# A change to a kernel

A Trainium2 kernel in raw Bass. Each change is traced through the code before it is run; then its result is given, and at the end why.

## The inputs

From the reference program:

~~~python
kernel_name = 'mk_perceiver_d1_seqx_r2_a02c39'
~~~

The reference program's inputs, by name, type and shape:

~~~text
x: float32 [32, 32, 512]
ctx_1024: float32 [32, 257, 512]
mask_BxS2_bf1: bool [32, 257]
L0_xattn_Wq: float32 [512, 512]
L0_xattn_bq: float32 [512]
L0_xattn_Wkv: float32 [512, 1024]
L0_xattn_bkv: float32 [1024]
L0_xattn_Wo: float32 [512, 512]
L0_xattn_bo: float32 [512]
L0_attn_c_attn_kernel: float32 [1536, 512]
L0_attn_c_attn_bias: float32 [1536]
L0_attn_c_proj_kernel: float32 [512, 512]
L0_attn_c_proj_bias: float32 [512]
L0_ffn_gate_w: float32 [8, 512]
L0_ffn_gate_b: float32 [8]
L0_ffn_expert_w: float32 [8, 512, 512]
L0_ffn_expert_b: float32 [8, 512]
~~~

## The kernel

This version passes the check below. Parts that the changes do not touch are left out, as marked.

~~~python
from contextlib import ExitStack
import numpy as np
import concourse.bass as bass
from concourse import mybir
F32 = mybir.dt.float32
F32R = mybir.dt.float32r
U8 = mybir.dt.uint8
U32 = mybir.dt.uint32
ALU = mybir.AluOpType
ACT = mybir.ActivationFunctionType
AX = mybir.AxisListType
P = 128
B, S, D, LK = 32, 32, 512, 257
H, HD = 16, 32
KC = D // P
G = H // 4
TILES = B * S // P
BT = P // S
NE = 8
LKP = LK + 1
EPS = 1e-5
X_SCALE = 64.0 ** -0.5
BLOW = 8.0
A_SCALE = float(np.float32(1.0) / np.sqrt(np.float32(HD)))
WQ, WK, WV, WO, AQ, AK, AV, AP_, E0 = range(9)
R_BQ, R_BV, R_BO, R_AQ, R_AK, R_AV, R_AP = range(7)
C_ID = 0
C_COSK = C_ID + P
C_SINK = C_COSK + LKP
C_COSQ = C_SINK + LKP
C_SINQ = C_COSQ + HD // 2
C_HMX = C_SINQ + HD // 2
C_HMS = C_HMX + 4
C_CAUSAL = C_HMS + 4
C_ALL = C_CAUSAL + S
# ... lines 36 to 53 left out
def perceiver(nc, x_in, ctx_in, ctx_last_in, mask_in, w_in, bias_in, bias_k_in, gate_w_in, gate_b_in,
              expert_b_in, const_in, out):
    with ExitStack() as top:
        def sem(name):
            return top.enter_context(nc.semaphore(name))
        def sbuf(stack, name, shape, dt=F32):
            return stack.enter_context(nc.sbuf_tensor(name, shape, dt))
        vlast_d = nc.dram_tensor("vlast_scratch", [B, D], F32, kind="Internal").ap()
# ... lines 62 to 64 left out
        whi = [sbuf(top, f"whi{i}", [P, KC, D], F32R) for i in range(4)]
        wlo = [sbuf(top, f"wlo{i}", [P, KC, D], F32R) for i in range(4)]
        wraw = [sbuf(top, f"wraw{i}", [P, KC, D]) for i in range(2)]
# ... lines 68 to 73 left out
        tick = sbuf(top, "tick", [1, G + 1])
        bank = [top.enter_context(nc.psum_tensor(f"bank{i}", [P, 512], F32)) for i in range(4)]
        quad = top.enter_context(nc.psum_tensor("quad", [P, 4, 512], F32))
        s_const, s_x, s_bias, s_maskin, s_clast, s_biask = (sem(n) for n in (
            "const_in", "x_in", "bias_in", "mask_in", "ctx_last_in", "bias_k_in"))
        s_wraw = [sem(f"weight_raw_in{i}") for i in range(2)]
        s_whi, s_wlo = sem("weight_hi_done"), sem("weight_lo_done")
        s_stats, s_mv, s_var, s_rstd, s_xn = (sem(n) for n in (
            "ln_stats_done", "ln_mv_done", "ln_var_done", "ln_rstd_done", "ln_xn_done"))
        def mm3(pe, psum, ahi, alo, bhi, blo, chunks=KC):
            for c in range(chunks):
                pe.matmul(psum, ahi(c), bhi(c), start=(c == 0), stop=False)
                pe.matmul(psum, ahi(c), blo(c), start=False, stop=False)
                last = pe.matmul(psum, alo(c), bhi(c), start=False, stop=(c == chunks - 1))
            return last
        def ln_dve_stats(dve, n, xt):
            dve.bn_stats(stats[:], xt).then_inc(s_stats, 1)
            dve.wait_ge(s_stats, n + 1)
            dve.memset(tick[:, G:G + 1], 0.0)
            dve.bn_aggr(mv[:], stats[:]).then_inc(s_mv, 1)
            dve.wait_ge(s_mv, n + 1)
            dve.tensor_scalar(vareps[:], mv[:, 1:2], EPS, None, ALU.add).then_inc(s_var, 1)
        def ln_pool(pool, n):
            pool.wait_ge(s_var, n + 1)
            pool.tensor_tensor(rstd[:], vareps[:], neghalf[:], ALU.pow).then_inc(s_rstd, 1)
        with ExitStack() as ph:
            def sb(name, shape, dt=F32):
                return sbuf(ph, name, shape, dt)
            maskb8 = sb("maskb8", [P, B, LK], U8)
            bias = sb("bias_cross", [P, R_AQ, D])
            bias_k = sb("bias_k", [P, 4])
# ... lines 105 to 131 left out
            ptp = quad[:, 1, :]
            extra = quad[:, 2, :]
            av = quad[:, 3, 0:P]
            s_zero = sem("zeroed")
            s_ctx = [sem(f"ctx_raw_in{i}") for i in range(2)]
            s_vx = [sem(f"v_extra_in{i}") for i in range(2)]
            (s_clhi, s_cllo, s_vl, s_vlsb, s_vlst, s_chi, s_clo, s_proj, s_kev, s_vev, s_kcos, s_ksin, s_kr, s_qbd,
# ... lines 139 to 152 left out
            @block.sync
            def _(sp):
                def weight(n):
                    if n >= 2:
                        sp.wait_ge(s_wlo, n - 1)
                    sp.dma_start(wraw[n % 2][:], w_in[n]).then_inc(s_wraw[n % 2], 16)
                def ctx(b, j):
                    sp.dma_start(craw[j % 2][:], ctx_in[b]).then_inc(s_ctx[j % 2], 16)
                def v_extra(b, j):
                    sp.dma_start(v[j % 2][0:1, 2, :], vlast_d[bass.ds(b, 1), :]).then_inc(s_vx[j % 2], 16)
                sp.dma_start(const[:], const_in).then_inc(s_const, 16)
                for t in range(TILES):
                    sp.dma_start(x[:, t, :], x_in[t * P:(t + 1) * P, :]).then_inc(s_x, 16)
                weight(WQ)
                weight(WK)
                sp.dma_start(bias[:], bias_in[0:R_AQ, :].partition_broadcast(P)).then_inc(s_bias, 16)
                sp.dma_start(bias_k[:], bias_k_in).then_inc(s_biask, 16)
                sp.dma_start(craw[1][:, :, 0:P], ctx_last_in).then_inc(s_clast, 16)
                ctx(0, 0)
                sp.dma_start(maskb8[:], mask_in.partition_broadcast(P)).then_inc(s_maskin, 16)
                weight(WV)
                weight(WO)
                sp.wait_ge(s_cllo, 1)
                ctx(1, 1)
                sp.wait_ge(s_vlsb, 1)
                sp.dma_start(vlast_d, xn[0:B, :]).then_inc(s_vlst, 16)
                sp.wait_ge(s_vlst, 16)
                sp.wait_ge(s_zero, 3)
                v_extra(0, 0)
                def step(t, j, last):
                    b = t * BT + j
                    if not (last and j == BT - 1):
                        if not (isinstance(t, int) and b == 0):
                            sp.wait_ge(s_av, b * G)
                        v_extra(b + 1, j + 1)
                    if not (last and j >= BT - 2):
                        sp.wait_ge(s_clo, b + 1)
                        ctx(b + 2, j)
                def body(t, last=False):
                    for j in range(BT):
                        step(t, j, last)
                body(0)
                weight(AQ)
                weight(AK)
                with sp.Fori(1, TILES - 1) as t:
                    body(t)
                body(TILES - 1, last=True)
                weight(AV)
                weight(AP_)
            @block.gpsimd
            def _(pool):
                pool.memset(neghalf[:], -0.5).then_inc(s_zero, 1)
                pool.memset(v[0][:, 2, :], 0.0).then_inc(s_zero, 1)
                pool.memset(v[1][:, 2, :], 0.0).then_inc(s_zero, 1)
                pool.memset(pr[:], 0.0).then_inc(s_zero, 1)
                pool.wait_ge(s_zero, 4)
                def k_sin(b):
                    pool.wait_ge(s_kev, (b + 1) * 4)
                    if not (isinstance(b, int) and b == 0):
                        pool.wait_ge(s_kr, b)
                    pool.tensor_tensor(ksin[:], kb[:], sink, ALU.mult).then_inc(s_ksin, 1)
                def q_blocks(b, t, j):
                    pool.wait_ge(s_qt, t + 1)
                    if not (isinstance(b, int) and b < 2):
                        pool.wait_ge(s_sc, (b - 1) * G)
                    q = qt[:, :, j * S:(j + 1) * S].unsqueeze(2).to_broadcast([P, G, 4, S])
                    pool.tensor_tensor(qbd[j % 2][:].rearrange("p g (h q) -> p g h q", h=4), q, hmx,
                                       ALU.mult).then_inc(s_qbd, 1)
                pool.wait_ge(s_const, 16)
                ln_pool(pool, 0)
                q_blocks(0, 0, 0)
                k_sin(0)
                def body(t, last=False):
                    for j in range(BT):
                        if not (last and j == BT - 1):
                            if j < BT - 1:
                                q_blocks(t * BT + j + 1, t, j + 1)
                            else:
                                q_blocks(t * BT + BT, t + 1, 0)
                            k_sin(t * BT + j + 1)
                        if j == 0 and not last:
                            ln_pool(pool, t + 1)
                body(0)
                with pool.Fori(1, TILES - 1) as t:
                    body(t)
                body(TILES - 1, last=True)
                ln_pool(pool, TILES)
            @block.scalar
            def _(act):
                def w_hi(n):
                    act.wait_ge(s_wraw[n % 2], 16 * (n // 2 + 1))
                    act.activation(whi[n % 4][:], wraw[n % 2][:], ACT.Copy).then_inc(s_whi, 1)
                def ctx_hi_at(t, j2):
                    b = t * BT + j2
                    act.wait_ge(s_ctx[j2 % 2], (t * 2 + j2 // 2 + 1) * 16)
                    if not (isinstance(b, int) and b < 2):
                        act.wait_ge(s_proj, (b - 1) * 6)
                    act.activation(chi[j2 % 2][:], craw[j2 % 2][:], ACT.Copy).then_inc(s_chi, 1)
                def k_evac(b, m):
                    act.wait_ge(s_proj, b * 6 + m + 1)
                    if m == 0 and not (isinstance(b, int) and b == 0):
                        act.wait_ge(s_kcos, b)
                        act.wait_ge(s_ksin, b)
                    act.activation(kb[:, m, :], proj[m % 3][:, 0:LKP], ACT.Identity,
                                   bias=bias_k[:, m:m + 1]).then_inc(s_kev, 1)
                def exp(b, g):
                    n = b * G + g
                    act.wait_ge(s_sm, n + 1)
                    if not (isinstance(b, int) and b == 0):
                        act.wait_ge(s_ptp, n - G + 1)
                    act.activation(pr[:, g, 0:LK], sm[g % 2][:], ACT.Exp, bias=nmax[:, g:g + 1], scale=-1.0,
                                   accum_out=rsum[:, g:g + 1]).then_inc(s_exp, 1)
# ... lines 265 to 270 left out
                def o_hi(b, t, j):
                    act.wait_ge(s_av, b * G + G)
                    if j == 0 and not (isinstance(t, int) and t == 0):
                        act.wait_ge(s_wo, t)
                    act.activation(othi[:, :, j * S:(j + 1) * S], av.rearrange("p (g q) -> p g q", g=G),
                                   ACT.Copy).then_inc(s_ohi, 1)
                def mask_bias(b, j):
                    if not (isinstance(b, int) and b < 2):
                        act.wait_ge(s_sm, (b - 1) * G)
                    act.activation(mb[j % 2][:], maskb8[:, b, :], ACT.Copy, bias=-3e38, scale=3e38).then_inc(s_mb, 1)
                def xt_hi(t):
                    act.wait_ge(s_xtp, t + 1)
                    if not (isinstance(t, int) and t == 0):
                        act.wait_ge(s_qmm, t)
                    act.activation(xthi[:], extra.rearrange("p (c n) -> p c n", c=KC), ACT.Copy).then_inc(s_xthi, 1)
                def qt_evac(t):
                    act.wait_ge(s_qtp, t + 1)
                    if not (isinstance(t, int) and t == 0):
                        act.wait_ge(s_qbd, t * BT)
                    act.activation(qt[:], extra.rearrange("p (g n) -> p g n", g=G), ACT.Copy).then_inc(s_qt, 1)
                act.wait_ge(s_const, 16)
                w_hi(WQ)
                w_hi(WK)
                xt_hi(0)
                act.wait_ge(s_clast, 16)
                act.activation(chi[1][:, :, 0:P], craw[1][:, :, 0:P], ACT.Copy).then_inc(s_clhi, 1)
                ctx_hi_at(0, 0)
                w_hi(WV)
                qt_evac(0)
                act.wait_ge(s_biask, 16)
                for m in range(4):
                    k_evac(0, m)
                w_hi(WO)
                act.wait_ge(s_maskin, 16)
                mask_bias(0, 0)
                act.wait_ge(s_vl, 1)
                ctx_hi_at(0, 1)
                act.wait_ge(s_zero, 4)
                def body(t, last=False):
                    for j in range(BT):
                        b = t * BT + j
                        more = not (last and j == BT - 1)
                        if more:
                            k_evac(b + 1, 0)
                        if j == 3 and not last:
                            qt_evac(t + 1)
                        if j == 1 and not last:
                            xt_hi(t + 1)
                        exp(b, 0)
                        if more:
                            k_evac(b + 1, 1)
                        exp(b, 1)
                        if more:
                            k_evac(b + 1, 2)
                        pt_evac(b, 0)
                        exp(b, 2)
                        if more:
                            k_evac(b + 1, 3)
                            mask_bias(b + 1, j + 1)
                        pt_evac(b, 1)
                        exp(b, 3)
                        if not (last and j >= BT - 2):
                            ctx_hi_at(t, j + 2)
                        pt_evac(b, 2)
                        pt_evac(b, 3)
                        o_hi(b, t, j)
                        if last and j == 0:
                            act.wait_ge(s_qmm, TILES)
                            w_hi(AQ)
                        if last and j == 2:
                            act.wait_ge(s_proj, B * 6)
                            w_hi(AK)
                            w_hi(AV)
                body(0)
                with act.Fori(1, TILES - 1) as t:
                    body(t)
                body(TILES - 1, last=True)
            @block.vector
            def _(dve):
                def w_lo(n):
                    dve.wait_ge(s_whi, n + 1)
                    dve.tensor_tensor(wlo[n % 4][:], wraw[n % 2][:], whi[n % 4][:].bitcast(F32),
                                      ALU.subtract).then_inc(s_wlo, 1)
                def ctx_lo(b, j):
                    dve.wait_ge(s_chi, b + 1)
                    dve.tensor_tensor(clo[j % 2][:], craw[j % 2][:], chi[j % 2][:].bitcast(F32),
                                      ALU.subtract).then_inc(s_clo, 1)
                def ln(t, xt):
                    ln_dve_stats(dve, t, xt)
                    dve.wait_ge(s_rstd, t + 1)
                    if not (isinstance(t, int) and t == 0):
                        dve.wait_ge(s_xtp, t)
                    dve.tensor_scalar(xn[:], xt, mv[:, 0:1], rstd[:, 0:1], ALU.subtract,
                                      ALU.mult).then_inc(s_xn, 1)
                def xt_lo(t):
                    dve.wait_ge(s_xthi, t + 1)
                    dve.tensor_tensor(xtlo[:], extra.rearrange("p (c n) -> p c n", c=KC), xthi[:].bitcast(F32),
                                      ALU.subtract).then_inc(s_xtlo, 1)
                def q_rope(t):
                    dve.wait_ge(s_qmm, t + 1)
                    if not (isinstance(t, int) and t == 0):
                        dve.wait_ge(s_qtp, t)
                    dve.tensor_tensor(qb[:], extra, bias[:, R_BQ, :], ALU.add).then_inc(s_qb, 1)
                    dve.wait_ge(s_qb, t + 1)
                    qv = qb[:].rearrange("p (a i) -> p a i", i=16)
                    dve.tensor_tensor(qcos[:].rearrange("p (a i) -> p a i", i=16), qv, cosq, ALU.mult)
                    dve.tensor_tensor(qsin[:].rearrange("p (a i) -> p a i", i=16), qv, sinq,
                                      ALU.mult).then_inc(s_qcos, 1)
                    dve.wait_ge(s_qcos, t + 1)
                    ev, od = slice(0, D // 2), slice(D // 2, D)
                    dve.tensor_tensor(qr[:, :, 0:64], qcos[:, ev].rearrange("p (g n) -> p g n", g=G),
                                      qsin[:, od].rearrange("p (g n) -> p g n", g=G), ALU.subtract)
                    dve.tensor_tensor(qr[:, :, 64:128], qsin[:, ev].rearrange("p (g n) -> p g n", g=G),
                                      qcos[:, od].rearrange("p (g n) -> p g n", g=G), ALU.add).then_inc(s_qr, 1)
                def k_cos(b):
                    dve.wait_ge(s_kev, (b + 1) * 4)
                    dve.tensor_tensor(kcos[:], kb[:], cosk, ALU.mult).then_inc(s_kcos, 1)
# ... lines 388 to 398 left out
                def v_evac(b, j, c):
                    dve.wait_ge(s_proj, b * 6 + 4 + c + 1)
                    if c == 0 and not (isinstance(b, int) and b < 2):
                        dve.wait_ge(s_av, (b - 1) * G)
                    dve.tensor_tensor(v[j % 2][:, c, :], proj[(4 + c) % 3][:], bias[:, R_BV, :],
                                      ALU.add).then_inc(s_vev, 1)
# ... lines 405 to 421 left out
                def o_lo(b, j):
                    dve.wait_ge(s_ohi, b + 1)
                    dve.tensor_tensor(otlo[:, :, j * S:(j + 1) * S], av.rearrange("p (g q) -> p g q", g=G),
                                      othi[:, :, j * S:(j + 1) * S].bitcast(F32), ALU.subtract).then_inc(s_olo, 1)
                def add_out(t):
                    dve.wait_ge(s_wo, t + 1)
                    dve.tensor_tensor(x[:, t, :], extra, x[:, t, :], ALU.add).then_inc(s_xwo, 1)
                    dve.wait_ge(s_xwo, t + 1)
                    dve.tensor_tensor(x[:, t, :], x[:, t, :], bias[:, R_BO, :], ALU.add).then_inc(s_xb, 1)
                dve.wait_ge(s_x, 16 * TILES)
                dve.wait_ge(s_zero, 1)
                ln(0, x[:, 0, :])
                w_lo(WQ)
                w_lo(WK)
                xt_lo(0)
                dve.wait_ge(s_clhi, 1)
                dve.tensor_tensor(clo[1][:, :, 0:P], craw[1][:, :, 0:P], chi[1][:, :, 0:P].bitcast(F32),
                                  ALU.subtract).then_inc(s_cllo, 1)
                ctx_lo(0, 0)
                dve.wait_ge(s_bias, 16)
                q_rope(0)
                w_lo(WV)
                k_cos(0)
                k_rotate(0, 0)
                dve.wait_ge(s_vl, 1)
                dve.wait_ge(s_xtp, 1)
                dve.tensor_tensor(xn[0:B, :], extra[0:B, :], bias[0:B, R_BV, :], ALU.add).then_inc(s_vlsb, 1)
                dve.wait_ge(s_vlst, 16)
                v_evac(0, 0, 0)
                v_evac(0, 0, 1)
                w_lo(WO)
                ctx_lo(1, 1)
                def body(t, first=False, last=False):
                    for j in range(BT):
                        b = t * BT + j
                        more = not (last and j == BT - 1)
                        if j == 1 and not last:
                            xt_lo(t + 1)
                        masked(b, j, 0)
                        masked(b, j, 1)
                        if j == 0 and not first:
                            add_out(t - 1)
                        norm(b, 0)
                        masked(b, j, 2)
                        norm(b, 1)
                        masked(b, j, 3)
                        if more:
                            k_cos(b + 1)
                        norm(b, 2)
                        norm(b, 3)
                        if more:
                            k_rotate(b + 1, j + 1)
                            v_evac(b + 1, j + 1, 0)
                        if not (last and j >= BT - 2):
                            ctx_lo(b + 2, j)
                        if j == 0 and not last:
                            ln(t + 1, x[:, t + 1, :])
                        if j == 2 and not last:
                            q_rope(t + 1)
                        if more:
                            v_evac(b + 1, j + 1, 1)
                        if last and j == 1:
                            w_lo(AQ)
                        if last and j == 3:
                            ln(TILES, x[:, 0, :])
                            w_lo(AK)
                            w_lo(AV)
                        o_lo(b, j)
# ... lines 490 to 495 left out
            def _(pe):
# ... lines 497 to 505 left out
                def q_product(t):
                    pe.wait_ge(s_xtlo, t + 1)
                    mm3(pe, extra, lambda c: xthi[:, c, :], lambda c: xtlo[:, c, :],
                        lambda c: whi[WQ][:, c, :], lambda c: wlo[WQ][:, c, :]).then_inc(s_qmm, 1)
                def q_transposed(t):
                    pe.wait_ge(s_qr, t + 1)
                    for g in range(G):
                        last = pe.transpose(extra[:, g * P:(g + 1) * P], qr[:, g, :], ident)
                    last.then_inc(s_qtp, 1)
                def k_product(b, j, m):
                    if m == 0:
                        pe.wait_ge(s_clo, b + 1)
                    if not (isinstance(b, int) and b == 0 and m < 3):
                        if m == 0:
                            pe.wait_ge(s_kev, b * 4)
                        elif m < 3:
                            pe.wait_ge(s_vev, b * 2 - 2 + m)
                        else:
                            pe.wait_ge(s_kev, b * 4 + 1)
                    mm3(pe, proj[m % 3][:, 0:LKP],
                        lambda c: whi[WK][:, c, m * P:(m + 1) * P], lambda c: wlo[WK][:, c, m * P:(m + 1) * P],
                        lambda c: chi[j % 2][:, c, :], lambda c: clo[j % 2][:, c, :]).then_inc(s_proj, 1)
                def v_product(b, j, u, part):
                    psum = proj[(4 + u) % 3][:]
                    if part == 0:
                        pe.wait_ge(s_kev, b * 4 + 2 + u)
                    for c in (0, 1) if part == 0 else (2, 3):
                        hi, lo = (a[j % 2][:, c, u * P:(u + 1) * P] for a in (chi, clo))
                        pe.matmul(psum, hi, whi[WV][:, c, :], start=(c == 0), stop=False)
                        pe.matmul(psum, hi, wlo[WV][:, c, :], start=False, stop=False)
                        last = pe.matmul(psum, lo, whi[WV][:, c, :], start=False, stop=(c == KC - 1))
                    if part == 1:
                        last.then_inc(s_proj, 1)
# ... lines 539 to 570 left out
                def out_product(t):
                    pe.wait_ge(s_olo, t * BT + BT)
                    pe.wait_ge(s_qt, t + 2 if not (isinstance(t, int) and t == TILES - 1) else TILES)
                    mm3(pe, extra, lambda c: othi[:, c, :], lambda c: otlo[:, c, :],
                        lambda c: whi[WO][:, c, :], lambda c: wlo[WO][:, c, :]).then_inc(s_wo, 1)
                pe.wait_ge(s_const, 16)
                xn_transposed(0)
                pe.wait_ge(s_wlo, WQ + 1)
                q_product(0)
                pe.wait_ge(s_wlo, WK + 1)
                for m in range(3):
                    k_product(0, 0, m)
                q_transposed(0)
                k_product(0, 0, 3)
                pe.wait_ge(s_wlo, WV + 1)
                pe.wait_ge(s_cllo, 1)
                pe.wait_ge(s_qt, 1)
                mm3(pe, extra, lambda c: chi[1][:, c, 0:P], lambda c: clo[1][:, c, 0:P],
                    lambda c: whi[WV][:, c, :], lambda c: wlo[WV][:, c, :]).then_inc(s_vl, 1)
                for u in range(2):
                    v_product(0, 0, u, 0)
                    v_product(0, 0, u, 1)
                pe.wait_ge(s_wlo, WO + 1)
                pe.wait_ge(s_vlsb, 1)
                def body(t, first=False, last=False):
                    for j in range(BT):
# ... lines 597 to 639 left out
        with ExitStack() as ph:
# ... lines 641 to 700 left out
            def first(t):
                return isinstance(t, int) and t == 0
# ... lines 703 to 706 left out
            def _(sp):
                sp.dma_start(bias[:], bias_in[R_AQ:7, :].partition_broadcast(P)).then_inc(s_bias2, 16)
                sp.dma_start(gate_w[:], gate_w_in).then_inc(s_gw, 16)
                sp.dma_start(gate_b[:], gate_b_in.unsqueeze(0).partition_broadcast(P)).then_inc(s_gb, 16)
                sp.dma_start(expert_b[:], expert_b_in).then_inc(s_eb, 16)
                def weight(n, slot):
                    sp.wait_ge(s_wlo, n - 1)
                    sp.dma_start(wraw[slot][:], w_in[n]).then_inc(s_wraw[slot], 16)
                with sp.Fori(0, NE // 2) as i:
                    for s in range(2):
                        weight(E0 + i * 2 + s, s)
                for t in range(TILES):
                    sp.wait_ge(s_acc, TILES * NE + t + 1)
                    sp.dma_start(out[t * P:(t + 1) * P, :], x[:, t, :]).then_inc(s_out, 16)
                sp.wait_ge(s_out, 16 * TILES)
            @block.gpsimd
            def _(pool):
                pool.iota(iota[:], [[1, NE]], base=0, channel_multiplier=0,
                          allow_small_or_imprecise_dtypes=True).then_inc(s_iota, 1)
                def less_max(t):
                    pool.wait_ge(s_max, t + 1)
                    pool.tensor_tensor(sm[:], sm[:], over_k(smax[:]), ALU.subtract).then_inc(s_msub, 1)
                def norm(t):
                    pool.wait_ge(s_sinv, t + 1)
                    pool.tensor_tensor(sm[:], sm[:], over_k(sinv[:]), ALU.mult).then_inc(s_norm, 1)
                def ffn_ln(t):
                    pool.wait_ge(s_var3, t + 1)
                    pool.tensor_tensor(rstd3[:], vareps3[:], neghalf[:], ALU.pow).then_inc(s_rstd3, 1)
                def proj_bias(t):
                    pool.wait_ge(s_xn, TILES + t + 1)
                    pool.tensor_tensor(x[:, t, :], x[:, t, :], bias[:, R_AP - R_AQ, :], ALU.add).then_inc(s_xpb, 1)
                def body(t, depth=2, last=False):
                    if depth >= 1:
                        norm(t - 1)
                    if depth >= 2:
                        ffn_ln(t - 2)
                    if not last:
                        ln_pool(pool, TILES + t + 1)
                    proj_bias(t)
                    less_max(t)
                pool.wait_ge(s_bias2, 16)
                body(0, depth=0)
                body(1, depth=1)
                with pool.Fori(2, TILES - 1) as t:
                    body(t)
                body(TILES - 1, last=True)
                norm(TILES - 1)
                ffn_ln(TILES - 2)
                ffn_ln(TILES - 1)
            @block.scalar
            def _(act):
                def w_hi(n, slot, raw, uses):
                    act.wait_ge(s_wraw[raw], uses)
                    act.activation(whi[slot][:], wraw[raw][:], ACT.Copy).then_inc(s_whi, 1)
                def xt_hi(t):
                    act.wait_ge(s_xtp, t + 1)
                    if not first(t):
                        act.wait_ge(s_vp, t)
                    act.activation(xthi[:], b_xt.rearrange("p (c n) -> p c n", c=KC), ACT.Copy).then_inc(s_xthi, 1)
# ... lines 766 to 780 left out
                def exp(t):
                    act.wait_ge(s_msub, t + 1)
                    act.activation(sm[:], sm[:], ACT.Exp, scale=A_SCALE).then_inc(s_exp, 1)
                def o_hi(t):
                    act.wait_ge(s_av, t + 1)
                    if not first(t):
                        act.wait_ge(s_cp, t)
                    act.activation(othi[:], b_av.rearrange("p (g n) -> p g n", g=G), ACT.Copy).then_inc(s_ohi, 1)
                def x3_hi(t):
                    act.wait_ge(s_ntp, t + 1)
                    if not first(t):
                        act.wait_ge(s_lgp, t)
                    act.activation(x3t[:], b_x3.rearrange("p (c n) -> p c n", c=KC), ACT.Copy).then_inc(s_x3t, 1)
                    cols = bass.ds(t * P, P)
                    act.activation(x3hi[:, :, cols], b_x3.rearrange("p (c n) -> p c n", c=KC),
                                   ACT.Copy).then_inc(s_x3hi, 1)
                xt_hi(0)
                w_hi(AP_, 3, 1, 64)
                def body(t, depth=2, last=False):
                    if depth >= 1:
                        exp(t - 1)
                        p_blocks(t - 1)
                    k_blocks(t)
                    if depth >= 1:
                        o_hi(t - 1)
                    if not last:
                        xt_hi(t + 1)
                    if depth >= 2:
                        x3_hi(t - 2)
# ... lines 810 to 813 left out
                body(TILES - 1, last=True)
                exp(TILES - 1)
                p_blocks(TILES - 1)
                w_hi(E0, 0, 0, 80)
                o_hi(TILES - 1)
                x3_hi(TILES - 2)
                w_hi(E0 + 1, 1, 1, 80)
                x3_hi(TILES - 1)
                act.wait_ge(s_gst, 1)
                act.activation(gexp[:], gap[:], ACT.Exp).then_inc(s_gexp, 1)
                for t in range(TILES):
                    act.wait_ge(s_gtp, t + 1)
                    act.activation(gt[:, t, :], ring[t][0:NE, 0:P], ACT.Copy).then_inc(s_gt, 1)
                def pair(i):
                    for s in range(2):
                        act.wait_ge(s_mm, (i * 2 + s + 2) * TILES)
                        w_hi(E0 + i * 2 + 2 + s, s, s, i * 16 + 96)
                with act.Fori(0, NE // 2 - 1) as i:
                    pair(i)
            @block.vector
            def _(dve):
                def w_lo(n, slot, raw):
                    dve.wait_ge(s_whi, n + 1)
                    dve.tensor_tensor(wlo[slot][:], wraw[raw][:], whi[slot][:].bitcast(F32),
                                      ALU.subtract).then_inc(s_wlo, 1)
                def ln_apply(t):
                    dve.wait_ge(s_rstd, TILES + t + 1)
# ... lines 841 to 858 left out
                def xt_lo(t):
                    dve.wait_ge(s_xthi, t + 1)
                    dve.tensor_tensor(xtlo[:], b_xt.rearrange("p (c n) -> p c n", c=KC), xthi[:].bitcast(F32),
                                      ALU.subtract).then_inc(s_xtlo, 1)
# ... lines 863 to 910 left out
                def body(t, depth=2, last=False):
                    if depth >= 2:
                        add_out(t - 2)
                    if depth >= 1:
                        inverse_sum(t - 1)
                    if depth >= 2:
                        ffn_ln_stats(t - 2)
                    if depth >= 3:
                        logits_evac(t - 3)
                    evac(t, 0)
                    q_by_batch(t)
                    if depth >= 2:
                        ffn_ln_apply(t - 2)
                    if not last:
                        ln_dve_stats(dve, TILES + t + 1, x[:, t + 1, :])
                    evac(t, 1)
                    k_by_batch(t)
                    if not last:
                        ln_apply(t + 1)
                    if depth == 0:
                        w_lo(AP_, 3, 1)
                    evac(t, 2)
                    if depth >= 1:
                        o_lo(t - 1)
                    mask_and_max(t)
                    if not last:
                        xt_lo(t + 1)
                    if depth >= 2:
                        x3_lo(t - 2)
# ... lines 940 to 945 left out
                T = TILES - 1
# ... lines 947 to 996 left out
                def pair(i, last=False):
                    for s in range(2):
                        for t in range(TILES):
                            add_expert(i * 2 + s, t)
                        if not last:
                            w_lo(E0 + i * 2 + 2 + s, s, s)
# ... lines 1003 to 1006 left out
            def _(pe):
# ... lines 1008 to 1015 left out
                    four_transposes(b_xt, xn).then_inc(s_xtp, 1)
                def qkv_product(t, u):
                    if first(t):
                        pe.wait_ge(s_wlo, AQ + u + 1)
                        pe.wait_ge(s_xtlo, t + 1)
                    else:
                        if u == 0:
                            pe.wait_ge(s_xtlo, t + 1)
                        pe.wait_ge((s_qsb, s_ksb, s_vsb)[u], t)
                    mm3(pe, (b_q, b_k, b_v)[u], lambda c: xthi[:, c, :], lambda c: xtlo[:, c, :],
                        lambda c: whi[u][:, c, :], lambda c: wlo[u][:, c, :]).then_inc((s_qp, s_kp, s_vp)[u], 1)
                def scores(t):
                    pe.wait_ge(s_kbd, t + 1)
# ... lines 1029 to 1048 left out
                def out_product(t):
                    pe.wait_ge(s_olo, t + 1)
                    if first(t):
                        pe.wait_ge(s_wlo, AP_ + 1)
                    else:
                        pe.wait_ge(s_xo, t)
                    mm3(pe, b_cp, lambda c: othi[:, c, :], lambda c: otlo[:, c, :],
                        lambda c: whi[3][:, c, :], lambda c: wlo[3][:, c, :]).then_inc(s_cp, 1)
                def x3_transposed(t):
                    pe.wait_ge(s_xn3, t + 1)
# ... lines 1059 to 1070 left out
                def body(t, depth=2, last=False):
                    qkv_product(t, 0)
                    if depth >= 1:
                        probs_transposed(t - 1)
                    qkv_product(t, 1)
                    qkv_product(t, 2)
                    if depth >= 1:
                        attend(t - 1)
                    scores(t)
                    if not last:
                        xn_transposed(t + 1)
                    if depth >= 2:
                        x3_transposed(t - 2)
                    if depth >= 1:
                        out_product(t - 1)
                    if depth >= 2:
                        gate_logits(t - 2)
# ... lines 1088 to 1094 left out
                T = TILES - 1
# ... lines 1096 to 1109 left out
                    pe.matmul(ring[t], gt[:, t, :], expert_b[:], start=True, stop=True).then_inc(s_mm, 1)
                def pair(i):
                    for s in range(2):
                        pe.wait_ge(s_wlo, i * 2 + E0 + s + 1)
                        for t in range(TILES):
                            pe.wait_ge(s_acc, (i * 2 + s) * TILES + t + 1)
                            cols = slice(t * P, (t + 1) * P)
                            mm3(pe, ring[t], lambda c: x3hi[:, c, cols], lambda c: x3lo[:, c, cols],
                                lambda c: whi[s][:, c, :], lambda c: wlo[s][:, c, :]).then_inc(s_mm, 1)
                with pe.Fori(0, NE // 2) as i:
                    pair(i)
def kernel(**inputs):
# ... lines 1122 to 1125 left out
    a = {k: _np.asarray(v) for k, v in inputs.items()}
    def chunks(w):
        return w.reshape(KC, P, -1).transpose(1, 0, 2)
    def even_odd(w):
        return w.reshape(-1, H, HD // 2, 2).transpose(0, 3, 1, 2).reshape(w.shape)
    wkv, bkv = a["L0_xattn_Wkv"], a["L0_xattn_bkv"]
    wa, ba = a["L0_attn_c_attn_kernel"], a["L0_attn_c_attn_bias"]
    mats = [even_odd(a["L0_xattn_Wq"]), even_odd(wkv[:, :D]), wkv[:, D:], a["L0_xattn_Wo"],
            wa[:D].T, wa[D:2 * D].T, wa[2 * D:].T, a["L0_attn_c_proj_kernel"].T, *a["L0_ffn_expert_w"]]
    ctx = a["ctx_1024"]
    ctx_t = _np.zeros((B, P, KC, LKP), _np.float32)
# ... lines 1137 to 1155 left out
    args = [nc.dram_tensor(k, v.shape, _mybir.dt.from_np(v.dtype), kind="ExternalInput").ap() for k, v in arrays.items()]
    out = nc.dram_tensor("out_dram", [B * S, D], _mybir.dt.float32, kind="ExternalOutput").ap()
# ... lines 1158 to 1161 left out
~~~

## The check

Each version is built for the chip and then run in the instruction-level simulator with its race detector on. The run must end, and the outputs must be finite and agree with the reference within bounds. A version can fail by a data race, a semaphore race, a deadlock, NaN or inf, wrong values, a read of memory that it has not written, or a refusal by the build. The simulator fills memory that was never written with NaN and refuses most reads of bytes that still belong to an earlier tile.

## Change 1, to the kernel above

~~~diff
--- before.py
+++ after.py
@@ -22,7 +22,7 @@
 X_SCALE = 64.0 ** -0.5
 BLOW = 8.0
 A_SCALE = float(np.float32(1.0) / np.sqrt(np.float32(HD)))
-WQ, WK, WV, WO, AQ, AK, AV, AP_, E0 = range(9)
+WK, WQ, WV, WO, AQ, AK, AV, AP_, E0 = range(9)
 R_BQ, R_BV, R_BO, R_AQ, R_AK, R_AV, R_AP = range(7)
 C_ID = 0
 C_COSK = C_ID + P
@@ -76,16 +76,21 @@
         quad = top.enter_context(nc.psum_tensor("quad", [P, 4, 512], F32))
         s_const, s_x, s_bias, s_maskin, s_clast, s_biask = (sem(n) for n in (
             "const_in", "x_in", "bias_in", "mask_in", "ctx_last_in", "bias_k_in"))
+        s_wk = sem("first_weight_chunks_in")
         s_wraw = [sem(f"weight_raw_in{i}") for i in range(2)]
         s_whi, s_wlo = sem("weight_hi_done"), sem("weight_lo_done")
         s_stats, s_mv, s_var, s_rstd, s_xn = (sem(n) for n in (
             "ln_stats_done", "ln_mv_done", "ln_var_done", "ln_rstd_done", "ln_xn_done"))
-        def mm3(pe, psum, ahi, alo, bhi, blo, chunks=KC):
+        def mm3(pe, psum, ahi, alo, bhi, blo, chunks=KC, before=None):
             for c in range(chunks):
+                if before is not None:
+                    before(c)
                 pe.matmul(psum, ahi(c), bhi(c), start=(c == 0), stop=False)
                 pe.matmul(psum, ahi(c), blo(c), start=False, stop=False)
                 last = pe.matmul(psum, alo(c), bhi(c), start=False, stop=(c == chunks - 1))
             return last
+        def raw_count(n):
+            return 16 * (n // 2 + n % 2)
         def ln_dve_stats(dve, n, xt):
             dve.bn_stats(stats[:], xt).then_inc(s_stats, 1)
             dve.wait_ge(s_stats, n + 1)
@@ -132,7 +137,7 @@
             ptp = quad[:, 1, :]
             extra = quad[:, 2, :]
             av = quad[:, 3, 0:P]
-            s_zero = sem("zeroed")
+            s_zero, s_wkhi, s_wklo = sem("zeroed"), sem("first_weight_hi_chunks"), sem("first_weight_lo_chunks")
             s_ctx = [sem(f"ctx_raw_in{i}") for i in range(2)]
             s_vx = [sem(f"v_extra_in{i}") for i in range(2)]
             (s_clhi, s_cllo, s_vl, s_vlsb, s_vlst, s_chi, s_clo, s_proj, s_kev, s_vev, s_kcos, s_ksin, s_kr, s_qbd,
@@ -153,25 +158,29 @@
             @block.sync
             def _(sp):
                 def weight(n):
-                    if n >= 2:
-                        sp.wait_ge(s_wlo, n - 1)
+                    if n == WK + 2:
+                        sp.wait_ge(s_wklo, KC)
+                    elif n > WK + 2:
+                        sp.wait_ge(s_wlo, n - 2)
                     sp.dma_start(wraw[n % 2][:], w_in[n]).then_inc(s_wraw[n % 2], 16)
                 def ctx(b, j):
                     sp.dma_start(craw[j % 2][:], ctx_in[b]).then_inc(s_ctx[j % 2], 16)
                 def v_extra(b, j):
                     sp.dma_start(v[j % 2][0:1, 2, :], vlast_d[bass.ds(b, 1), :]).then_inc(s_vx[j % 2], 16)
+                ctx(0, 0)
+                for c in range(KC):
+                    sp.dma_start(wraw[0][:, c, :], w_in[WK][:, c, :]).then_inc(s_wk, 16)
+                sp.dma_start(x[:, 0, :], x_in[0:P, :]).then_inc(s_x, 16)
                 sp.dma_start(const[:], const_in).then_inc(s_const, 16)
-                for t in range(TILES):
+                sp.dma_start(bias_k[:], bias_k_in).then_inc(s_biask, 16)
+                weight(WQ)
+                sp.dma_start(bias[:], bias_in[0:R_AQ, :].partition_broadcast(P)).then_inc(s_bias, 16)
+                weight(WV)
+                sp.dma_start(craw[1][:, :, 0:P], ctx_last_in).then_inc(s_clast, 16)
+                sp.dma_start(maskb8[:], mask_in.partition_broadcast(P)).then_inc(s_maskin, 16)
+                weight(WO)
+                for t in range(1, TILES):
                     sp.dma_start(x[:, t, :], x_in[t * P:(t + 1) * P, :]).then_inc(s_x, 16)
-                weight(WQ)
-                weight(WK)
-                sp.dma_start(bias[:], bias_in[0:R_AQ, :].partition_broadcast(P)).then_inc(s_bias, 16)
-                sp.dma_start(bias_k[:], bias_k_in).then_inc(s_biask, 16)
-                sp.dma_start(craw[1][:, :, 0:P], ctx_last_in).then_inc(s_clast, 16)
-                ctx(0, 0)
-                sp.dma_start(maskb8[:], mask_in.partition_broadcast(P)).then_inc(s_maskin, 16)
-                weight(WV)
-                weight(WO)
                 sp.wait_ge(s_cllo, 1)
                 ctx(1, 1)
                 sp.wait_ge(s_vlsb, 1)
@@ -220,8 +229,11 @@
                                        ALU.mult).then_inc(s_qbd, 1)
                 pool.wait_ge(s_const, 16)
                 ln_pool(pool, 0)
+                k_sin(0)
                 q_blocks(0, 0, 0)
-                k_sin(0)
+                pool.wait_ge(s_whi, WO)
+                pool.wait_ge(s_wlo, WO - 1)
+                pool.tensor_tensor(wlo[WO][:], wraw[WO % 2][:], whi[WO][:].bitcast(F32), ALU.subtract).then_inc(s_wlo, 1)
                 def body(t, last=False):
                     for j in range(BT):
                         if not (last and j == BT - 1):
@@ -240,7 +252,7 @@
             @block.scalar
             def _(act):
                 def w_hi(n):
-                    act.wait_ge(s_wraw[n % 2], 16 * (n // 2 + 1))
+                    act.wait_ge(s_wraw[n % 2], raw_count(n))
                     act.activation(whi[n % 4][:], wraw[n % 2][:], ACT.Copy).then_inc(s_whi, 1)
                 def ctx_hi_at(t, j2):
                     b = t * BT + j2
@@ -288,19 +300,21 @@
                     if not (isinstance(t, int) and t == 0):
                         act.wait_ge(s_qbd, t * BT)
                     act.activation(qt[:], extra.rearrange("p (g n) -> p g n", g=G), ACT.Copy).then_inc(s_qt, 1)
-                act.wait_ge(s_const, 16)
+                ctx_hi_at(0, 0)
+                for c in range(KC):
+                    act.wait_ge(s_wk, 16 * (c + 1))
+                    act.activation(whi[WK][:, c, :], wraw[0][:, c, :], ACT.Copy).then_inc(s_wkhi, 1)
+                act.wait_ge(s_biask, 16)
+                k_evac(0, 0)
                 w_hi(WQ)
-                w_hi(WK)
+                for m in range(1, 4):
+                    k_evac(0, m)
                 xt_hi(0)
+                w_hi(WV)
                 act.wait_ge(s_clast, 16)
                 act.activation(chi[1][:, :, 0:P], craw[1][:, :, 0:P], ACT.Copy).then_inc(s_clhi, 1)
-                ctx_hi_at(0, 0)
-                w_hi(WV)
+                w_hi(WO)
                 qt_evac(0)
-                act.wait_ge(s_biask, 16)
-                for m in range(4):
-                    k_evac(0, m)
-                w_hi(WO)
                 act.wait_ge(s_maskin, 16)
                 mask_bias(0, 0)
                 act.wait_ge(s_vl, 1)
@@ -348,7 +362,7 @@
             @block.vector
             def _(dve):
                 def w_lo(n):
-                    dve.wait_ge(s_whi, n + 1)
+                    dve.wait_ge(s_whi, n)
                     dve.tensor_tensor(wlo[n % 4][:], wraw[n % 2][:], whi[n % 4][:].bitcast(F32),
                                       ALU.subtract).then_inc(s_wlo, 1)
                 def ctx_lo(b, j):
@@ -428,29 +442,33 @@
                     dve.tensor_tensor(x[:, t, :], extra, x[:, t, :], ALU.add).then_inc(s_xwo, 1)
                     dve.wait_ge(s_xwo, t + 1)
                     dve.tensor_tensor(x[:, t, :], x[:, t, :], bias[:, R_BO, :], ALU.add).then_inc(s_xb, 1)
-                dve.wait_ge(s_x, 16 * TILES)
+                ctx_lo(0, 0)
+                for c in range(KC):
+                    dve.wait_ge(s_wkhi, c + 1)
+                    dve.tensor_tensor(wlo[WK][:, c, :], wraw[0][:, c, :], whi[WK][:, c, :].bitcast(F32),
+                                      ALU.subtract).then_inc(s_wklo, 1)
+                dve.wait_ge(s_x, 16)
                 dve.wait_ge(s_zero, 1)
                 ln(0, x[:, 0, :])
                 w_lo(WQ)
-                w_lo(WK)
+                dve.wait_ge(s_const, 16)
+                k_cos(0)
                 xt_lo(0)
+                w_lo(WV)
+                dve.wait_ge(s_bias, 16)
+                q_rope(0)
                 dve.wait_ge(s_clhi, 1)
                 dve.tensor_tensor(clo[1][:, :, 0:P], craw[1][:, :, 0:P], chi[1][:, :, 0:P].bitcast(F32),
                                   ALU.subtract).then_inc(s_cllo, 1)
-                ctx_lo(0, 0)
-                dve.wait_ge(s_bias, 16)
-                q_rope(0)
-                w_lo(WV)
-                k_cos(0)
                 k_rotate(0, 0)
+                v_evac(0, 0, 0)
+                v_evac(0, 0, 1)
                 dve.wait_ge(s_vl, 1)
                 dve.wait_ge(s_xtp, 1)
                 dve.tensor_tensor(xn[0:B, :], extra[0:B, :], bias[0:B, R_BV, :], ALU.add).then_inc(s_vlsb, 1)
                 dve.wait_ge(s_vlst, 16)
-                v_evac(0, 0, 0)
-                v_evac(0, 0, 1)
-                w_lo(WO)
                 ctx_lo(1, 1)
+                dve.wait_ge(s_x, 16 * TILES)
                 def body(t, first=False, last=False):
                     for j in range(BT):
                         b = t * BT + j
@@ -512,6 +530,8 @@
                     for g in range(G):
                         last = pe.transpose(extra[:, g * P:(g + 1) * P], qr[:, g, :], ident)
                     last.then_inc(s_qtp, 1)
+                def wk_chunk(c):
+                    pe.wait_ge(s_wklo, c + 1)
                 def k_product(b, j, m):
                     if m == 0:
                         pe.wait_ge(s_clo, b + 1)
@@ -524,7 +544,8 @@
                             pe.wait_ge(s_kev, b * 4 + 1)
                     mm3(pe, proj[m % 3][:, 0:LKP],
                         lambda c: whi[WK][:, c, m * P:(m + 1) * P], lambda c: wlo[WK][:, c, m * P:(m + 1) * P],
-                        lambda c: chi[j % 2][:, c, :], lambda c: clo[j % 2][:, c, :]).then_inc(s_proj, 1)
+                        lambda c: chi[j % 2][:, c, :], lambda c: clo[j % 2][:, c, :],
+                        before=wk_chunk if isinstance(b, int) and b == 0 and m == 0 else None).then_inc(s_proj, 1)
                 def v_product(b, j, u, part):
                     psum = proj[(4 + u) % 3][:]
                     if part == 0:
@@ -571,26 +592,24 @@
                 def out_product(t):
                     pe.wait_ge(s_olo, t * BT + BT)
                     pe.wait_ge(s_qt, t + 2 if not (isinstance(t, int) and t == TILES - 1) else TILES)
+                    pe.wait_ge(s_wlo, WO)
                     mm3(pe, extra, lambda c: othi[:, c, :], lambda c: otlo[:, c, :],
                         lambda c: whi[WO][:, c, :], lambda c: wlo[WO][:, c, :]).then_inc(s_wo, 1)
+                for m in range(4):
+                    k_product(0, 0, m)
                 pe.wait_ge(s_const, 16)
                 xn_transposed(0)
-                pe.wait_ge(s_wlo, WQ + 1)
+                pe.wait_ge(s_wlo, WQ)
                 q_product(0)
-                pe.wait_ge(s_wlo, WK + 1)
-                for m in range(3):
-                    k_product(0, 0, m)
+                pe.wait_ge(s_wlo, WV)
+                for u in range(2):
+                    v_product(0, 0, u, 0)
+                    v_product(0, 0, u, 1)
                 q_transposed(0)
-                k_product(0, 0, 3)
-                pe.wait_ge(s_wlo, WV + 1)
                 pe.wait_ge(s_cllo, 1)
                 pe.wait_ge(s_qt, 1)
                 mm3(pe, extra, lambda c: chi[1][:, c, 0:P], lambda c: clo[1][:, c, 0:P],
                     lambda c: whi[WV][:, c, :], lambda c: wlo[WV][:, c, :]).then_inc(s_vl, 1)
-                for u in range(2):
-                    v_product(0, 0, u, 0)
-                    v_product(0, 0, u, 1)
-                pe.wait_ge(s_wlo, WO + 1)
                 pe.wait_ge(s_vlsb, 1)
                 def body(t, first=False, last=False):
                     for j in range(BT):
@@ -710,7 +729,7 @@
                 sp.dma_start(gate_b[:], gate_b_in.unsqueeze(0).partition_broadcast(P)).then_inc(s_gb, 16)
                 sp.dma_start(expert_b[:], expert_b_in).then_inc(s_eb, 16)
                 def weight(n, slot):
-                    sp.wait_ge(s_wlo, n - 1)
+                    sp.wait_ge(s_wlo, n - 2)
                     sp.dma_start(wraw[slot][:], w_in[n]).then_inc(s_wraw[slot], 16)
                 with sp.Fori(0, NE // 2) as i:
                     for s in range(2):
@@ -795,7 +814,7 @@
                     act.activation(x3hi[:, :, cols], b_x3.rearrange("p (c n) -> p c n", c=KC),
                                    ACT.Copy).then_inc(s_x3hi, 1)
                 xt_hi(0)
-                w_hi(AP_, 3, 1, 64)
+                w_hi(AP_, 3, 1, raw_count(AP_))
                 def body(t, depth=2, last=False):
                     if depth >= 1:
                         exp(t - 1)
@@ -814,10 +833,10 @@
                 body(TILES - 1, last=True)
                 exp(TILES - 1)
                 p_blocks(TILES - 1)
-                w_hi(E0, 0, 0, 80)
+                w_hi(E0, 0, 0, raw_count(E0))
                 o_hi(TILES - 1)
                 x3_hi(TILES - 2)
-                w_hi(E0 + 1, 1, 1, 80)
+                w_hi(E0 + 1, 1, 1, raw_count(E0 + 1))
                 x3_hi(TILES - 1)
                 act.wait_ge(s_gst, 1)
                 act.activation(gexp[:], gap[:], ACT.Exp).then_inc(s_gexp, 1)
@@ -827,13 +846,13 @@
                 def pair(i):
                     for s in range(2):
                         act.wait_ge(s_mm, (i * 2 + s + 2) * TILES)
-                        w_hi(E0 + i * 2 + 2 + s, s, s, i * 16 + 96)
+                        w_hi(E0 + i * 2 + 2 + s, s, s, i * 16 + raw_count(E0 + 2 + s))
                 with act.Fori(0, NE // 2 - 1) as i:
                     pair(i)
             @block.vector
             def _(dve):
                 def w_lo(n, slot, raw):
-                    dve.wait_ge(s_whi, n + 1)
+                    dve.wait_ge(s_whi, n)
                     dve.tensor_tensor(wlo[slot][:], wraw[raw][:], whi[slot][:].bitcast(F32),
                                       ALU.subtract).then_inc(s_wlo, 1)
                 def ln_apply(t):
@@ -1016,7 +1035,7 @@
                     four_transposes(b_xt, xn).then_inc(s_xtp, 1)
                 def qkv_product(t, u):
                     if first(t):
-                        pe.wait_ge(s_wlo, AQ + u + 1)
+                        pe.wait_ge(s_wlo, AQ + u)
                         pe.wait_ge(s_xtlo, t + 1)
                     else:
                         if u == 0:
@@ -1049,7 +1068,7 @@
                 def out_product(t):
                     pe.wait_ge(s_olo, t + 1)
                     if first(t):
-                        pe.wait_ge(s_wlo, AP_ + 1)
+                        pe.wait_ge(s_wlo, AP_)
                     else:
                         pe.wait_ge(s_xo, t)
                     mm3(pe, b_cp, lambda c: othi[:, c, :], lambda c: otlo[:, c, :],
@@ -1110,7 +1129,7 @@
                     pe.matmul(ring[t], gt[:, t, :], expert_b[:], start=True, stop=True).then_inc(s_mm, 1)
                 def pair(i):
                     for s in range(2):
-                        pe.wait_ge(s_wlo, i * 2 + E0 + s + 1)
+                        pe.wait_ge(s_wlo, i * 2 + E0 + s)
                         for t in range(TILES):
                             pe.wait_ge(s_acc, (i * 2 + s) * TILES + t + 1)
                             cols = slice(t * P, (t + 1) * P)
@@ -1130,7 +1149,7 @@
         return w.reshape(-1, H, HD // 2, 2).transpose(0, 3, 1, 2).reshape(w.shape)
     wkv, bkv = a["L0_xattn_Wkv"], a["L0_xattn_bkv"]
     wa, ba = a["L0_attn_c_attn_kernel"], a["L0_attn_c_attn_bias"]
-    mats = [even_odd(a["L0_xattn_Wq"]), even_odd(wkv[:, :D]), wkv[:, D:], a["L0_xattn_Wo"],
+    mats = [even_odd(wkv[:, :D]), even_odd(a["L0_xattn_Wq"]), wkv[:, D:], a["L0_xattn_Wo"],
             wa[:D].T, wa[D:2 * D].T, wa[2 * D:].T, a["L0_attn_c_proj_kernel"].T, *a["L0_ffn_expert_w"]]
     ctx = a["ctx_1024"]
     ctx_t = _np.zeros((B, P, KC, LKP), _np.float32)
~~~

### Trace

1. The hunks in order.
   - Constants: WK=0, WQ=1; the others keep their numbers.
   - New `s_wk`; `mm3` gets `before`; `raw_count(n)` is added.
   - New `s_wkhi`, `s_wklo`.
   - SP: new wait in `weight`, and a new load order. WK arrives in four chunk DMAs into `wraw[0]` on `s_wk`, and x tiles 1..7 come late.
   - Pool: `k_sin(0)` first, then the WO low part into `wlo[3]`.
   - ACT: `w_hi` threshold, chunked `whi[0]`, new prologue order.
   - DVE: `w_lo` waits for n, chunked `wlo[0]`, new prologue order.
   - PE: chunk waits in `k_product(0,0,0)`, a wait in `out_product`, new prologue order.
   - Second phase: thresholds on `s_wlo`, `s_whi`, `s_wraw` shift.
   - Host: `mats` swaps its first two entries.

2. Do the raw counts match? WK does not increment `s_wraw[0]`. The increments on slot 0 are WV 16, AQ 32, AV 48, E0 64, E0+2 80. `raw_count` gives 2→16, 4→32, 6→48, 8→64, 10→80. Slot 1: WQ 16, WO 32, AK 48, AP_ 64, E0+1 80, E0+3 96; `raw_count` gives 1→16, 3→32, 5→48, 7→64, 9→80, 11→96. In `pair(i)` the term `i * 16 + raw_count(E0 + 2 + s)` adds one load per slot per trip. All agree.

3. Do `s_whi` and `s_wlo` match? WK increments neither. WQ is 1, WV 2, WO 3, AQ 4, up to E0 8. `dve.wait_ge(s_whi, n)` fits. Pool waits for `s_whi` 3 and `s_wlo` 2, then raises `s_wlo` to 3. SP for AQ waits 2 (WV's low part has read `wraw[0]`), for AK 3, for AV 4, for E0 6. Middle expert n=12 waits 10, the low part of n=10 in the same slot. PE waits of `AQ + u`, `AP_` and `E0 + s + i * 2` are the matching counts. `s_wlo` now has two incrementing engines. `out_product` waits for 3 before `s_wo`, and DVE's `add_out` waits on `s_wo` long before `w_lo(AQ)`. So the Pool increment precedes DVE's fourth.

4. Does the prologue deadlock? SP issues ctx 0, four WK chunks, x tile 0, const, bias_k and WQ. ACT makes chi[0], then the WK chunks; DVE makes clo[0] and `s_wklo` 4. PE forms `k_product(0,0,0)`, giving `s_proj` 1. ACT runs `k_evac(0,0)`, then `w_hi(WQ)`. PE's m=3 waits `s_kev` 1, which is met. SP's WV waits `s_wklo` 4, met. SP's WO waits `s_wlo` 1, which comes after `ln(0, ...)`; that needs x tile 0 and Pool's `ln_pool(pool, 0)`, and const was already issued. `k_cos(0)` needs `s_kev` 4, which ACT reaches before `xt_hi(0)`. PE then does `q_product(0)`, waits `s_wlo` 2, and forms V into proj[1] and proj[2] behind `s_kev` 2 and 3. `q_rope(0)` needs only `s_qmm` 1 and bias, so `q_transposed(0)` can proceed. ACT's `w_hi(WO)` needs `s_wraw[1]` 32, whose DMA waits for no later ACT work. The vl product follows `s_qt` 1 and `s_cllo` 1, and both are reachable. No cycle appears in the printed lines; `xn_transposed` is partly left out.

5. Are the prologue buffers safe? `extra` goes from x transposes to the q product behind `s_xtlo`, to q transposes behind `s_qr`, to vl behind `s_qt`. `ctx(1, 1)` rewrites `craw[1]` after `s_cllo`. `ctx_hi_at(0, 1)` and `ctx_lo(1, 1)` follow `s_vl`. These are ordered.

6. `dve.wait_ge(s_x, 16)` with eight DMAs on `s_x`: can another tile's DMA fill the count? Tiles 1..7 are issued after `weight(WO)`, which waits `s_wlo` 1. That increment comes from `w_lo(WQ)`, behind the `s_x` wait in DVE's program. Only tile 0 can supply the 16. The later wait is for the full total. Closed by SP's wait in `weight(WO)`.

7. The same question for `s_wk`. SP runs `sp.dma_start(wraw[0][:, c, :], w_in[WK][:, c, :]).then_inc(s_wk, 16)` for c = 0..3 with no wait between them, so four DMAs are in flight on one semaphore. ACT runs `act.wait_ge(s_wk, 16 * (c + 1))` and reads chunk c at once. The Trainium skill's page "DMA: Bandwidth & Descriptors" says that a DMA completes in up to 16 separate increments, that completion is not FIFO per issuing engine, and that with two in-flight DMAs on one semaphore the wait can pass before the earlier one has landed. A 128-partition chunk uses 16 engines, so each DMA posts 16 increments. With chunk 0 at 15 and chunk 1 at 1, the value is 16 and ACT copies `wraw[0][:, 0, :]` with part of it stale or unwritten. Chunks 1 and 2 have the same defect; only the wait for 64 is sound. No line orders chunk 1's increments after ACT's first wait. The unchanged loads either use a semaphore with one outstanding DMA between waits (`s_ctx[j % 2]`, `s_wraw[n % 2]`) or wait for the total. This is a wait that different increments can meet.

8. Who reuses WK's slot after the renumbering? `w_hi(n)` writes `whi[n % 4]`, so AQ=4 writes `whi[0]`, which is now WK; before, it was WQ. The guard is unchanged: at the last body, j=0, `act.wait_ge(s_qmm, TILES)` then `w_hi(AQ)`. `s_qmm` counts q products, the readers of `whi[1]`. At that moment b=28 and ACT's evacuations prove only the K products of b=29. The K products for b=30 and 31 still have to read `whi[WK]`, `whi[0]`. `act.wait_ge(s_proj, B * 6)` stands only at j=2, after AQ was written. At j=1 DVE's `w_lo(AQ)` overwrites `wlo[0]` likewise.

9. Does anything else hold AQ back? `raw_count(4)` = 32 is met early in phase one, as SP issues AQ after `body(0)`. ACT program order does not wait for batch 30's K products, whose evacuation starts at j=1. So a data race on `whi[0]` follows, with AQ values used for K of the last batches. AK into `whi[1]` (WQ) is guarded by `s_proj` and is safe.

10. Remaining: Pool's subtract reads and writes SBUF only, with no PSUM operand. The Trainium skill does not say whether Pool may write this 32-bit dtype. `mats` and the WK/WQ indices agree, and `bias` rows do not move.

11. Weighing. Two faults stand. The `s_wk` thresholds are ambiguous in the first microseconds: intermediate waits on four concurrent DMAs. The overwrite of `whi[0]` and `wlo[0]` by AQ is definite but lies in the last tile of phase one. The structural semaphore fault is reached first if the detector judges DMA increments as unordered, so a semaphore race is forecast. The data race on `whi[0]` is second in line, and catches the version if the chunk waits are accepted.

Verdict before the run: it fails with a semaphore race (chance of passing: 3 in 100).

### Result

The version failed with a semaphore race.

~~~text
SemaphoreRace: Activation (I-318) waits for semaphore $106 first_weight_chunks_in >= 16, which can be met by SP (I-53) (incremented it to 16) and also by SP (I-56) (incremented it to 64): on hardware the wait may pass after either.
~~~

## Trying a fix

Step 7 found it: Activation's I-318 waits for first_weight_chunks_in >= 16 while SP's I-53 to I-56 share that semaphore. Each chunk needs its own. Steps 8 and 9 name a second fault, mended too: AQ overwrites WK's slot 0 before the last K products.

~~~diff
--- before.py
+++ after.py
@@ -77,5 +77,5 @@
         s_const, s_x, s_bias, s_maskin, s_clast, s_biask = (sem(n) for n in (
             "const_in", "x_in", "bias_in", "mask_in", "ctx_last_in", "bias_k_in"))
-        s_wk = sem("first_weight_chunks_in")
+        s_wk = [sem(f"first_weight_chunk_in{c}") for c in range(KC)]
         s_wraw = [sem(f"weight_raw_in{i}") for i in range(2)]
         s_whi, s_wlo = sem("weight_hi_done"), sem("weight_lo_done")
@@ -170,5 +170,5 @@
                 ctx(0, 0)
                 for c in range(KC):
-                    sp.dma_start(wraw[0][:, c, :], w_in[WK][:, c, :]).then_inc(s_wk, 16)
+                    sp.dma_start(wraw[0][:, c, :], w_in[WK][:, c, :]).then_inc(s_wk[c], 16)
                 sp.dma_start(x[:, 0, :], x_in[0:P, :]).then_inc(s_x, 16)
                 sp.dma_start(const[:], const_in).then_inc(s_const, 16)
@@ -303,5 +303,5 @@
                 ctx_hi_at(0, 0)
                 for c in range(KC):
-                    act.wait_ge(s_wk, 16 * (c + 1))
+                    act.wait_ge(s_wk[c], 16)
                     act.activation(whi[WK][:, c, :], wraw[0][:, c, :], ACT.Copy).then_inc(s_wkhi, 1)
                 act.wait_ge(s_biask, 16)
@@ -349,9 +349,8 @@
                         pt_evac(b, 3)
                         o_hi(b, t, j)
-                        if last and j == 0:
+                        if last and j == 2:
                             act.wait_ge(s_qmm, TILES)
+                            act.wait_ge(s_proj, B * 6)
                             w_hi(AQ)
-                        if last and j == 2:
-                            act.wait_ge(s_proj, B * 6)
                             w_hi(AK)
                             w_hi(AV)
@@ -499,5 +498,5 @@
                         if more:
                             v_evac(b + 1, j + 1, 1)
-                        if last and j == 1:
+                        if last and j == 2:
                             w_lo(AQ)
                         if last and j == 3:
~~~

Each chunk wait now has one DMA that can meet it, and AQ enters slot 0 only after s_proj reaches B * 6. The moved w_lo(AQ) could deadlock, but v_evac before it already waits for that count and o_lo after it already waits for ACT's o_hi. AV's load then follows s_wlo 4. Three more semaphores must fit, and left-out lines may hide another fault; both risks look modest. Chance of passing: 85 in 100.

The patched version passed the check.

The pass confirms the two mends together; neither was run alone, and the patched version was not run on a chip. The patch cures the fault: each chunk count has one source, and the chunked load keeps its overlap. It gives up AQ's earlier split, whose halves move to j == 2 from j == 0 and j == 1. The kept `act.wait_ge(s_qmm, TILES)` adds no order beside the `s_proj` wait.

## Why change 1 failed

The deciding rule is in the message, a wait that different increments can meet, and the Trainium skill's "DMA: Bandwidth & Descriptors" advises one semaphore per in-flight slot: a transfer that is waited for alone while others are in flight on its semaphore needs its own, unless their increments are ordered after the wait or after the increments that it counts. A shared one is sound where the wait is for the full total. Before the change, WK came whole in one DMA on `s_wraw[1]`, and the next load into that buffer waited for `s_wlo`.

A chip could be harmed too: ACT could copy a chunk of `wraw[0]` that is partly unlanded into `whi[WK]`. That is not run, but the skill page reports stale reads on trn2 from this pattern.

The trace in hindsight. The forecast was right. Step 7 decided it, with the correct cause and arithmetic.

Step 9's remark that AK into `whi[1]` (WQ) is guarded by `s_proj` holds, although `s_proj` counts K and V products and `whi[1]` is read by the q products. The K products of b = 31 wait for `s_clo` 32, and DVE raises it after `q_rope(7)`, which waits for `s_qmm` 8. The failing version also has the direct guard `act.wait_ge(s_qmm, TILES)`, with TILES = 8, earlier in ACT's program; the patched version keeps that wait, now at j == 2.

The second fault, of steps 8 and 9, holds in the code, but no run showed it: the only failing run reported the semaphore race. The patched version does not have it, since `w_hi(AQ)` now follows `act.wait_ge(s_proj, B * 6)` and `w_lo(AQ)` moved to j == 2. In the original kernel WK was 1, and the AK copy into that slot had this guard. The pass also shows that step 4's path, partly unseen through `xn_transposed`, does not deadlock in the patched version.

To carry over. When one load is split into several DMAs in flight on one semaphore, check every wait below the full total: each partial threshold can be met by a mix of transfers, unless the increments that it does not count are ordered after the wait or after the increments that it counts. When weight indices are renumbered, recheck which reader each `n % 4` slot reuse waits for.
